# A change to a kernel

A Trainium2 kernel in raw Bass. Each change is traced through the code before it is run; then its result is given, and at the end why.

## The inputs

From the reference program:

~~~python
kernel_name = 'mk_gnn_ffn_d2_gnn_r32_04d515'
~~~

The reference program's inputs, by name, type and shape:

~~~text
x: float32 [256, 512]
src: int32 [8192]
dst: int32 [8192]
edge_type_2: int32 [8192]
edge_weight: float32 [8192]
L0_gnn_emb_1: float32 [512, 128]
L0_gnn_emb_2: float32 [512, 128]
L0_gnn_alpha_p: float32 [1]
L0_gnn_beta_p: float32 [1]
L0_ffn_router_w: float32 [16, 512]
L0_ffn_gate_w: float32 [16, 512, 1024]
L0_ffn_up_w: float32 [16, 512, 1024]
L0_ffn_down_w: float32 [16, 1024, 512]
L1_gnn_basis1: float32 [30, 512, 512]
L1_gnn_att1: float32 [2, 30]
L1_gnn_gate_w1: float32 [2, 512, 1]
L1_gnn_root1: float32 [512, 512]
L1_gnn_bias1: float32 [512]
L1_gnn_basis2: float32 [30, 512, 512]
L1_gnn_att2: float32 [2, 30]
L1_gnn_gate_w2: float32 [2, 512, 1]
L1_gnn_root2: float32 [512, 512]
L1_gnn_bias2: float32 [512]
L1_ffn_Wr: float32 [512, 8]
L1_ffn_W1: float32 [8, 512, 64]
L1_ffn_b1: float32 [8, 64]
L1_ffn_W2: float32 [8, 64, 512]
L1_ffn_b2: float32 [8, 512]
~~~

## The kernel

This version passes the check below. Parts that the changes do not touch are left out, as marked.

~~~python
from contextlib import ExitStack
import concourse.bass as bass
from concourse import mybir
F32 = mybir.dt.float32
BF16 = mybir.dt.bfloat16
I32 = mybir.dt.int32
ALU = mybir.AluOpType
ACT = mybir.ActivationFunctionType
AX = mybir.AxisListType
P = 128
N = 256
NT = N // P
H = 512
HC = H // P
E_EDGES = 8192
ECH = E_EDGES // P
ITERS = 5
NE, FF = 16, 1024
NR = NE + 4
CAP = 64
NB = 30
# ... lines 22 to 29 stand in the diff
_at = 0
for _name, _n in (("ident", P), ("before", P), ("ones", P), ("diag16", 16), ("block16", 8),
                  ("regroup", P),
                  ("earlier_expert", NE * NE), ("tie_order", NT * N), ("iota", N), ("slots", 2 * CAP)):
# ... lines 34 to 40 stand in the diff
class Chain:
    def __init__(self, eng, sem, base=0):
        self.eng, self.sem, self.base, self.n = eng, sem, base, 0
    def link(self, ins):
        self.n += 1
        ins.then_inc(self.sem, 1)
        self.eng.wait_ge(self.sem, self.base + self.n)
def build(nc, x_d, src_d, dst_d, type_d, ew_d, emb1_d, emb2_d, alpha_d, beta_d, rw_d, gate_d, up_d, down_d,
          basis1_d, att1_d, gw1_d, root1_d, bias1_d, basis2_d, att2_d, gw2_d, root2_d, bias2_d,
          wr_d, w1_d, b1_d, w2_d, b2_d, const_d, out_d):
    with ExitStack() as ctx:
        def sb(name, shape, dt=F32):
            return ctx.enter_context(nc.sbuf_tensor(name, shape, dt))
        def sem(name):
            return ctx.enter_context(nc.semaphore(name))
        bank = [ctx.enter_context(nc.psum_tensor(f"bank{i}", [P, 512], F32)) for i in range(8)]
        ring = sb("ring", [P, 6, 4096])
        wcomb = sb("wcomb", [P, 2 * WC, H])
        const = sb("const", [P, NCONST])
        def cst(name):
            a, b = CONST[name]
            return const[:, a:b]
        ident = cst("ident")
        iota_b = sb("iota_b", [P, N], BF16)
        zero_b = sb("zero_b", [P, 512], BF16)
# ... lines 66 to 68 left out
        CT = sb("CT", [P, 2, NT, N])
        attw = [sb(f"attw{l}", [P, BG, 2, 16]) for l in range(2)]
        atts = sb("atts", [P, 2, BG, 2])
        wstage = sb("wstage", [P, 2, H])
        root = sb("root", [P, HC, H])
        attb = [sb(f"attb{l}", [P, 2, NB]) for l in range(2)]
        rwT = sb("rwT", [P, HC, NR])
        bias = [sb(f"bias{l}", [P, H]) for l in range(2)]
        stat = sb("stat", [P, NT, 6])
        mv = sb("mv", [P, NT, 2])
        rstd = sb("rstd", [P, NT])
# ... lines 80 to 86 stand in the diff
        x12T = area[:, 5120:5632]
# ... lines 88 to 103 stand in the diff
        act1T = area[:, 1024:2048].rearrange("p (c n) -> p c n", c=HC)
        cmp = area[:, 2048:4096].bitcast(BF16).rearrange("p (t e s) -> p t e s", t=NT, e=E2)
        sgn = area[:, 4096:6144].bitcast(BF16).rearrange("p (t e s) -> p t e s", t=NT, e=E2)
        rw_sb = area[0:NR, 5632:6144]
        idx_i = sb("idx_i", [P, 3, ECH], I32)
        ew = sb("ew", [P, ECH])
        edge = sb("edge", [P, 7, ECH])
        wpart = sb("wpart", [P, 3, ECH], BF16)
        wr = sb("wr", [P, HC, E2])
        b1 = sb("b1", [P, E2 * F2])
        b2 = sb("b2", [E2, H])
# ... lines 115 to 118 left out
        den, rden, ra, rb = (sm(12 + 2 * i, 2) for i in range(4))
# ... lines 120 to 129 left out
        over = sm(848, 32).rearrange("p (t e) -> p t e", t=NT)
# ... lines 131 to 139 left out
        sig = sm(800, 16).rearrange("p (t e) -> p t e", t=NT)
# ... lines 141 to 151 stand in the diff
        basis_loaded = [sem(f"basis_loaded{q}") for q in range(2)]
# ... lines 153 to 164 left out
        attw_ready = sem("attw_ready")
        onehot_ready, onehot_scaled, onehot_used = sem("onehot_ready"), sem("onehot_scaled"), sem("onehot_used")
        combined = [sem(f"combined{q}") for q in range(2)]
# ... lines 168 to 170 left out
        late_loaded = [sem(f"late_loaded{n}") for n in range(WC - EARLY)]
        late_combined, late_staged, late_regrouped, late_copied = (
            sem(n) for n in ("late_combined", "late_staged", "late_regrouped", "late_copied"))
# ... lines 174 to 185 stand in the diff
        glog_done, gate_sig, gx_ready, YT_done, YT_copied, rgcn_done, rgcn_added = (
            sem(n) for n in ("glog_done", "gate_sig", "gx_ready", "YT_done", "YT_copied", "rgcn_done", "rgcn_added"))
# ... lines 188 to 193 left out
        over_counted, over_summed, over_flag = sem("over_counted"), sem("over_summed"), sem("over_flag")
        rest_loaded, rest_gate_up, rest_silu, rest_hid, rest_hidT, rest_hidT_copied, rest_down, rest_added = (
            sem(n) for n in ("rest_loaded", "rest_gate_up", "rest_silu", "rest_hid", "rest_hidT", "rest_hidT_copied",
# ... lines 197 to 202 stand in the diff
            def basis_chunk(basis_d, c, slots, loaded):
                for g in range(BG):
# ... lines 205 to 218 stand in the diff
                             gate_d[bass.ds(e, 1)].rearrange("e (c p) f -> p (e c) f", p=P)).then_inc(gate_loaded[q], 16)
                sp.dma_start(ring[:, u, :].rearrange("p (c f) -> p c f", c=HC),
                             up_d[bass.ds(e, 1)].rearrange("e (c p) f -> p (e c) f", p=P)).then_inc(up_loaded[q], 16)
            def expert_down(e, q):
# ... lines 223 to 228 stand in the diff
            expert_weights(1, 1)
            expert_down(1, 1)
            with sp.Fori(1, NE // 2) as i:
                for q in range(2):
                    sp.wait_ge(up_done, 2 * i + q - 1)
# ... lines 234 to 241 stand in the diff
                with sp.Fori(0, NE) as e:
                    sp.wait_ge(rest_added, e * NT + 1)
# ... lines 244 to 256 stand in the diff
                             w1_d[:, c * P:(c + 1) * P, :].rearrange("e p f -> p e f")).then_inc(ld_ffn, 16)
            sp.wait_ge(x_final, 1)
            sp.dma_start(out_d.rearrange("(t p) n -> p t n", p=P), x[:]).then_inc(stored, 16)
            sp.wait_ge(stored, 16)
        @block.gpsimd
        def _(pool):
# ... lines 263 to 287 stand in the diff
                    act.activation(rstd[:, t:t + 1], rstd[:, t:t + 1], ACT.Sqrt).then_inc(std_ready, 1)
# ... lines 289 to 295 stand in the diff
                act.copy(wstage[:, q], bank[3 + q][:]).then_inc(wstaged[q], 1)
            def keep(q, n):
# ... lines 298 to 351 stand in the diff
                for q in range(2):
# ... lines 353 to 358 stand in the diff
                with act.Fori(0, NE) as e:
                    for k in range(2 * NT):
                        act.wait_ge(rest_gate_up, e * 2 * NT + k + 1)
# ... lines 362 to 370 stand in the diff
                act.activation(gates, bank[7][:, 0:4], ACT.Sigmoid).then_inc(gate_sig, 1)
# ... lines 372 to 387 stand in the diff
            act.wait_ge(prob_copied, 1)
            act.wait_ge(pb_done, 1)
            for k, half in enumerate((range(E2 // 2, E2), range(E2 // 2))):
                wait(act, tied, k)
# ... lines 392 to 400 left out
        def _(dve):
            chain = Chain(dve, dve_chain)
            link = chain.link
            def layer_norm(n, finish_x=None):
                for t in range(NT):
                    if finish_x:
                        finish_x(t)
                    link(dve.bn_stats(stat[:, t], x[:, t]))
                    link(dve.bn_aggr(mv[:, t], stat[:, t]))
                    dve.tensor_scalar(rstd[:, t:t + 1], mv[:, t, 1:2], EPS, None, ALU.add).then_inc(var_ready, 1)
                    dve.wait_ge(std_ready, NT * (n - 1) + t + 1)
                    link(dve.reciprocal(rstd[:, t:t + 1], rstd[:, t:t + 1]))
                    dve.tensor_scalar(h[:, t], x[:, t], mv[:, t, 0:1], rstd[:, t:t + 1], ALU.subtract,
                                      ALU.mult).then_inc(normed, 1)
# ... lines 415 to 429 left out
            dve.wait_ge(ld_const, 16)
            link(dve.tensor_copy(iota_b[:], cst("iota")))
            def edge_onehots(i, first=False):
                for k in range(NOH):
                    ch = i * NOH + k
                    col = [edge[:, m, bass.ds(ch, 1)] for m in range(5)]
                    if not first:
# ... lines 437 to 446 stand in the diff
                    nb = BK[g] // 16
                    link(dve.tensor_tensor(attp[:, l, :, 0:nb], attb[l][:, :, 8 * g:8 * g + nb],
                                           cst("block16")[:, 0:nb].unsqueeze(1).broadcast_to([P, 2, nb]), ALU.mult))
# ... lines 450 to 470 stand in the diff
            link(dve.reciprocal(rinv, rsum))
            A = bank[0][:].rearrange("p (t s) -> p t s", t=NT)
            for t in range(NT):
                link(dve.scalar_tensor_tensor(V[:, t], sim_e[:, t], rinv[:, t:t + 1], A[:, t], ALU.mult, ALU.mult,
                                              accum_out=norm[:, t:t + 1]))
# ... lines 476 to 484 stand in the diff
            link(dve.reciprocal(rden, den))
            link(dve.tensor_scalar(ra, rden, alpha, None, ALU.mult))
            link(dve.tensor_scalar(rb, rden, beta, None, ALU.mult))
            for t in range(NT):
# ... lines 489 to 501 stand in the diff
# ... lines 502 to 505 left out
            dve.tensor_scalar(m1, m1, -1.0, None, ALU.mult).then_inc(rmax_ready, 1)
# ... lines 507 to 530 left out
            dve.tensor_reduce(over_n, over, AX.XY, ALU.add).then_inc(over_counted, 1)
            dve.wait_ge(over_summed, 1)
            dve.tensor_copy(flag[:], bank[7][0:1, 128:129]).then_inc(over_flag, 1)
            slots = cst("slots")
            def select(e, q):
                for t in range(NT):
                    dve.tensor_scalar(S[q][:, t], slots[:, 0:CAP], posm[:, t, bass.ds(e, 1)], None,
# ... lines 538 to 559 stand in the diff
# ... lines 560 to 563 left out
            dve.wait_ge(scattered, NE)
            for t in range(NT):
                link(dve.tensor_tensor(x[:, t], x[:, t], bank[t][:], ALU.add))
            with dve.If(dve.value_load(flag[:], min_val=0, max_val=NT * P * NE) > 0):
                dve.tensor_copy(small[:, 1022:1023], over_n).then_inc(rest_added, 1)
                with dve.Fori(0, NE) as e:
                    for t in range(NT):
                        for f in range(2):
                            k = 2 * t + f
# ... lines 573 to 579 stand in the diff
                dve.wait_ge(rest_added, NE * NT + 1)
            layer_norm(3)
            dve.wait_ge(ld_small, 16 * 5)
            for l in range(2):
                copy_hT(3 + l)
                dve.wait_ge(gate_sig, l + 1)
                for t in range(NT):
                    dve.tensor_scalar(gx[:, 0, t], h[:, t], gates[:, 2 * t:2 * t + 1], None,
                                      ALU.mult).then_inc(gx_ready, 1)
# ... lines 589 to 653 left out
        def _(pe):
            def mm(out, lhsT, rhs, start, stop):
                return pe.matmul(out, lhsT, rhs, start=start, stop=stop, skip_group_check=True)
# ... lines 657 to 662 left out
            def edges(ch, k):
                pe.wait_ge(onehot_ready, ch + 1)
# ... lines 665 to 673 stand in the diff
                    for j in range(4):
                        ins = mm(acc[32 * j:32 * j + 32, :], attw[l][0:BK[g], g].rearrange("p r i -> p (r i)"),
                                 ring[0:BK[g], slots[g // 2], (g % 2 * 4 + j) * H:(g % 2 * 4 + j + 1) * H],
                                 g == 0, g == BG - 1)
                return ins
            def combine_early(l, q, n):
                pe.wait_ge(basis_loaded[q], (n + 1) * 16 * BASIS_DMAS)
                wait(pe, wcopied[q], n)
                combine(l, (2 * q, 2 * q + 1), bank[3 + q]).then_inc(combined[q], 1)
# ... lines 683 to 702 stand in the diff
# ... lines 703 to 707 left out
# ... lines 708 to 746 stand in the diff
            for t in range(NT):
# ... lines 748 to 786 stand in the diff
# ... lines 787 to 789 left out
                wait(pe, hid_ready, e)
# ... lines 791 to 797 left out
# ... lines 798 to 807 stand in the diff
                for c in range(HC):
                    for f in range(2):
# ... lines 810 to 816 stand in the diff
            expert(0, 0, first=True)
# ... lines 818 to 825 left out
            with pe.If(pe.value_load(flag[:], min_val=0, max_val=NT * P * NE) > 0):
                with pe.Fori(0, NE) as e:
                    pe.wait_ge(rest_loaded, e * 48 + 48)
                    for t in range(NT):
                        for f in range(2):
                            k = 2 * t + f
                            for w, b in ((0, 2), (1, 3)):
                                for c in range(HC):
                                    ins = mm(bank[b][:], hT[:, c, t * P:(t + 1) * P],
                                             ring[:, w, c * FF + f * 512:c * FF + f * 512 + 512], c == 0, c == HC - 1)
# ... lines 836 to 842 stand in the diff
# ... lines 843 to 847 left out
# ... lines 848 to 858 stand in the diff
# ... lines 859 to 862 left out
                pe.wait_ge(ld_root, 16 * (l + 1))
# ... lines 864 to 866 left out
                ins.then_inc(root_used, 1)
# ... lines 868 to 874 stand in the diff
# ... lines 875 to 880 left out
# ... lines 881 to 900 stand in the diff
                ins = mm(bank[7][0:E2, 0:N], wr[:, c], hT[:, c], c == 0, c == HC - 1)
# ... lines 902 to 978 left out
~~~

## The check

Each version is built for the chip and then run in the instruction-level simulator with its race detector on. The run must end, and the outputs must be finite and agree with the reference within bounds. A version can fail by a data race, a semaphore race, a deadlock, NaN or inf, wrong values, a read of memory that it has not written, or a refusal by the build. The simulator fills memory that was never written with NaN and refuses most reads of bytes that still belong to an earlier tile. The race detector takes semaphore waits and drains, with what follows from them, as order. Queue order serves between TensorE's matmuls and transposes, except in the row-tile case below; on another engine it does not order a compute instruction's write after an earlier compute instruction's read, whatever the distance. It also counts as data races, when nothing orders them, two engines on one PSUM bank and 32-partition quadrant, reads included; two matmuls from different row tiles of one tiling mode into one bank and quadrant; and two Pool instructions in which different Q7 cores both read or both write the same 16 partitions, the cores being counted from each operand's start partition. A wait on an engine's compute instruction covers its earlier compute instructions. Most reads of SBUF or PSUM bytes last written under another tensor's name are refused, padding included.

## Change 1, to the kernel above

~~~diff
--- before.py
+++ after.py
@@ -22,8 +22,10 @@
 BK = [P, P, P, (NB - 24) * 16]
 BG = len(BK)
 WC = H // 64
-EARLY = WC // 2
-EPC = 8
+EARLY = 2
+EPAIRS = 3
+EPC = 12
+EFIRST = ECH - 2 * EPC * (EPAIRS - 1)
 E2, F2, C2 = 8, 64, 128
 EPS = 1e-5
 CONST = {}
@@ -34,7 +36,7 @@
     CONST[_name] = (_at, _at + _n)
     _at += _n
 NCONST = _at
-LIMIT = CAP
+LIMIT = 30
 def wait(eng, sem, value):
     if not (isinstance(value, int) and value <= 0):
         eng.wait_ge(sem, value)
@@ -80,7 +82,7 @@
         area = sb("area", [P, 4096 + 2048])
         small = sb("small", [P, 1024])
         NOH = 4
-        onehot = area[:, 0:NOH * 6 * N // 2].bitcast(BF16).rearrange("p (q k n) -> p q k n", q=NOH, k=6)
+        onehot = area[:, 0:NOH * 5 * N // 2].bitcast(BF16).rearrange("p (q k n) -> p q k n", q=NOH, k=5)
         emb = area[:, 3072:4096].rearrange("p (k c d) -> p k c d", k=2, c=HC)
         sim_e = area[:, 4096:4608].rearrange("p (t s) -> p t s", t=NT)
         lrelu = area[:, 4608:5120].rearrange("p (t s) -> p t s", t=NT)
@@ -88,16 +90,16 @@
         V = area[:, 0:512].rearrange("p (t s) -> p t s", t=NT)
         VT = area[:, 512:1024].rearrange("p (t s) -> p t s", t=NT)
         inb = area[:, 1024:2048].rearrange("p (t n) -> p t n", t=NT)
-        Csb = area[:, 2048:3072].rearrange("p (t r s) -> p t r s", t=NT, r=2)
         out5 = area[:, 3072:5120].rearrange("p (q t n) -> p q t n", q=2, t=NT)
-        xg = [area[:, 256 * q:256 * q + 256].rearrange("p (c s) -> p c s", c=HC) for q in range(2)]
-        S = [area[:, 512 + 128 * q:640 + 128 * q].rearrange("p (t s) -> p t s", t=NT) for q in range(2)]
-        SW = [area[:, 768 + 256 * q:1024 + 256 * q].rearrange("p (t s) -> p t s", t=NT) for q in range(2)]
-        ST = [area[:, 1280 + 256 * q:1536 + 256 * q] for q in range(2)]
+        xg = [area[:, 512 * q:512 * q + 256].rearrange("p (c s) -> p c s", c=HC) for q in range(2)]
+        ST = [area[:, 512 * q + 256:512 * q + 512] for q in range(2)]
+        S = [area[:, 1024 + 128 * q:1152 + 128 * q].rearrange("p (t s) -> p t s", t=NT) for q in range(2)]
+        SW = [area[:, 1280 + 256 * q:1536 + 256 * q].rearrange("p (t s) -> p t s", t=NT) for q in range(2)]
         sg = area[:, 1792:2304]
         hid = [area[:, 2304 + 512 * q:2816 + 512 * q] for q in range(2)]
         hidT = [area[:, 3328 + 512 * q:3840 + 512 * q] for q in range(2)]
         y = [area[:, 4352 + 512 * q:4864 + 512 * q] for q in range(2)]
+        count_onehot = area[:, 5376:6144].bitcast(BF16).rearrange("p (q k n) -> p q k n", q=2, k=3)
         gx = area[:, 0:2048].rearrange("p (r t n) -> p r t n", r=2, t=NT)
         YT = area[:, 2048:4096].rearrange("p (c n) -> p c n", c=WC)
         act1 = area[:, 0:1024].rearrange("p (t n) -> p t n", t=NT)
@@ -141,11 +143,11 @@
         tie = sm(816, 16).rearrange("p (t e) -> p t e", t=NT)
         sel = sm(832, 16).rearrange("p (t e) -> p t e", t=NT)
         SLOT = [(4, 5, 0), (1, 2, 3)]
-        LATE = [((4, 5), 4), ((0, 1), 4), ((2, 3), 4), ((4, 5), 4)]
+        LATE = [((4, 5), (0, 1), (2, 3))[n % 3] for n in range(WC - EARLY)]
         def w1v():
-            return ring[:, 0, 0:2048].rearrange("p (c n) -> p c n", c=HC)
+            return ring[:, 4, 0:2048].rearrange("p (c n) -> p c n", c=HC)
         def w2v():
-            return ring[:, 0, 2048:4096].rearrange("p (c n) -> p c n", c=HC)
+            return ring[:, 4, 2048:4096].rearrange("p (c n) -> p c n", c=HC)
         ld_const, ld_x, ld_edges, ld_emb, ld_ab, ld_rw, ld_att, ld_small, ld_root, ld_ffn = (
             sem(n) for n in ("ld_const", "ld_x", "ld_edges", "ld_emb", "ld_ab", "ld_rw", "ld_att", "ld_small",
                              "ld_root", "ld_ffn"))
@@ -174,12 +176,11 @@
         root_used = sem("root_used")
         ab_ready = sem("ab_ready")
         V_ready, VT_done, VT_copied = sem("V_ready"), sem("VT_done"), sem("VT_copied")
-        C_copied, CT_done, CT_copied = sem("C_copied"), sem("CT_done"), sem("CT_copied")
+        count_ready, count_used, CT_copied = sem("count_ready"), sem("count_used"), sem("CT_copied")
         step_done, step_added = sem("step_done"), sem("step_added")
         router_done, rmax_ready, rexp_done, mask_ready, pos_done, routed = (
             sem(n) for n in ("router_done", "rmax_ready", "rexp_done", "mask_ready", "pos_done", "routed"))
-        S_ready, xg_done, xg_copied, ST_done, ST_copied = (
-            sem(n) for n in ("S_ready", "xg_done", "xg_copied", "ST_done", "ST_copied"))
+        S_ready, gathered, gather_copied = (sem(n) for n in ("S_ready", "gathered", "gather_copied"))
         gate_done, up_done, silu_done, hid_ready, hidT_done, hidT_copied, down_done, y_copied, scattered = (
             sem(n) for n in ("gate_done", "up_done", "silu_done", "hid_ready", "hidT_done", "hidT_copied",
                              "down_done", "y_copied", "scattered"))
@@ -197,6 +198,9 @@
                              "rest_down", "rest_added"))
         stored = sem("stored")
         block = ctx.enter_context(nc.Block())
+        CPE = ECH // NE
+        def step_bank(k, t):
+            return bank[((6, 7), (5, 0))[k % 2][t]][:]
         BASIS_DMAS = BG
         @block.sync
         def _(sp):
@@ -205,14 +209,19 @@
                     rows = basis_d[8 * g:8 * g + BK[g] // 16, bass.ds(c * 64, 64), :]
                     sp.dma_start(ring[0:BK[g], slots[g // 2], g % 2 * 4 * H:(g % 2 + 1) * 4 * H],
                                  rows.rearrange("b (i j) o -> b i (j o)", j=4)).then_inc(loaded, 16)
+            for k, e_d in enumerate((src_d, dst_d, type_d)):
+                sp.dma_start(idx_i[:, k], e_d.rearrange("(p c) -> p c", p=P)).then_inc(ld_edges, 16)
+            sp.dma_start(ew[:], ew_d.rearrange("(p c) -> p c", p=P)).then_inc(ld_edges, 16)
+            sp.dma_start(const[:], const_d).then_inc(ld_const, 16)
+            sp.dma_start(x[:], x_d.rearrange("(t p) n -> p t n", p=P)).then_inc(ld_x, 16)
+            for k, e_d in enumerate((emb1_d, emb2_d)):
+                sp.dma_start(emb[:, k], e_d.rearrange("(c p) d -> p c d", p=P)).then_inc(ld_emb, 16)
             for q in range(2):
                 basis_chunk(basis1_d, q, (2 * q, 2 * q + 1), basis_loaded[q])
-            for basis_d, first, end, before in ((basis1_d, 1, WC // 2, 0), (basis2_d, 0, EARLY // 2, WC // 2)):
-                with sp.Fori(first, end) as i:
-                    for q in range(2):
-                        sp.wait_ge(combined[q], i + before)
-                        basis_chunk(basis_d, 2 * i + q, (2 * q, 2 * q + 1), basis_loaded[q])
-            sp.dma_start(root[:], root1_d.rearrange("(c p) n -> p c n", p=P)).then_inc(ld_root, 16)
+            with sp.Fori(1, WC // 2) as i:
+                for q in range(2):
+                    sp.wait_ge(combined[q], i)
+                    basis_chunk(basis1_d, 2 * i + q, (2 * q, 2 * q + 1), basis_loaded[q])
             def expert_weights(e, q):
                 g, u, d = SLOT[q]
                 sp.dma_start(ring[:, g, :].rearrange("p (c f) -> p c f", c=HC),
@@ -223,6 +232,10 @@
                 sp.dma_start(ring[:, SLOT[q][2], :].rearrange("p (c n) -> p c n", c=FF // P),
                              down_d[bass.ds(e, 1)].rearrange("e (c p) n -> p (e c) n", p=P)).then_inc(down_loaded[q], 16)
             expert_weights(0, 0)
+            for i in range(EARLY // 2):
+                for q in range(2):
+                    sp.wait_ge(combined[q], WC // 2 + i)
+                    basis_chunk(basis2_d, 2 * i + q, (2 * q, 2 * q + 1), basis_loaded[q])
             sp.wait_ge(combined[0], (WC + EARLY) // 2)
             expert_down(0, 0)
             sp.wait_ge(combined[1], (WC + EARLY) // 2)
@@ -234,8 +247,14 @@
                     expert_weights(2 * i + q, q)
                     sp.wait_ge(down_done, 2 * i + q - 1)
                     expert_down(2 * i + q, q)
+            sp.dma_start(root[:], root1_d.rearrange("(c p) n -> p c n", p=P)).then_inc(ld_root, 16)
+            for l, b_d in enumerate((bias1_d, bias2_d)):
+                sp.dma_start(bias[l][:], b_d.unsqueeze(0).broadcast_to([P, H])).then_inc(ld_small, 16)
+            sp.dma_start(wr[:], wr_d.rearrange("(c p) e -> p c e", p=P)).then_inc(ld_small, 16)
+            sp.dma_start(b1[:], b1_d.rearrange("e f -> (e f)").unsqueeze(0).broadcast_to([P, E2 * F2])).then_inc(ld_small, 16)
+            sp.dma_start(b2[:], b2_d).then_inc(ld_small, 16)
             sp.wait_ge(up_done, NE - 1)
-            basis_chunk(basis2_d, EARLY, LATE[0][0], late_loaded[0])
+            basis_chunk(basis2_d, EARLY, LATE[0], late_loaded[0])
             sp.wait_ge(scattered, NE)
             sp.wait_ge(over_flag, 1)
             with sp.If(sp.value_load(flag[:], min_val=0, max_val=NT * P * NE) > 0):
@@ -244,13 +263,13 @@
                     for k, (w_d, n) in enumerate(((gate_d, HC), (up_d, HC), (down_d, FF // P))):
                         sp.dma_start(ring[:, k, :].rearrange("p (c f) -> p c f", c=n),
                                      w_d[bass.ds(e, 1)].rearrange("e (c p) f -> p (e c) f", p=P)).then_inc(rest_loaded, 16)
-            basis_chunk(basis2_d, EARLY + 1, LATE[1][0], late_loaded[1])
-            sp.wait_ge(root_used, 1)
-            sp.dma_start(root[:], root2_d.rearrange("(c p) n -> p c n", p=P)).then_inc(ld_root, 16)
-            basis_chunk(basis2_d, EARLY + 2, LATE[2][0], late_loaded[2])
-            sp.wait_ge(late_combined, 1)
-            basis_chunk(basis2_d, EARLY + 3, LATE[3][0], late_loaded[3])
-            sp.wait_ge(late_combined, 2)
+            for n in range(1, WC - EARLY):
+                if n == 3:
+                    sp.wait_ge(root_used, 1)
+                    sp.dma_start(root[:], root2_d.rearrange("(c p) n -> p c n", p=P)).then_inc(ld_root, 16)
+                wait(sp, late_combined, n - 2)
+                basis_chunk(basis2_d, EARLY + n, LATE[n], late_loaded[n])
+            sp.wait_ge(late_combined, 4)
             sp.dma_start(w2v(), w2_d.rearrange("e f n -> (e f) n").rearrange("(c p) n -> p c n", p=P)).then_inc(ld_ffn, 16)
             for c in range(HC):
                 sp.dma_start(w1v()[:, c].rearrange("p (e f) -> p e f", e=E2),
@@ -263,25 +282,13 @@
             pool.memset(zero_b[:], 0.0).then_inc(zeros_set, 1)
         @block.scalar
         def _(act):
-            for k, e_d in enumerate((src_d, dst_d, type_d)):
-                act.dma_start(idx_i[:, k], e_d.rearrange("(p c) -> p c", p=P)).then_inc(ld_edges, 16)
-            act.dma_start(ew[:], ew_d.rearrange("(p c) -> p c", p=P)).then_inc(ld_edges, 16)
-            act.dma_start(const[:], const_d).then_inc(ld_const, 16)
             for l, a_d in enumerate((att1_d, att2_d)):
                 act.dma_start(attb[l][:], a_d.unsqueeze(0).broadcast_to([P, 2, NB])).then_inc(ld_att, 16)
-            act.dma_start(x[:], x_d.rearrange("(t p) n -> p t n", p=P)).then_inc(ld_x, 16)
-            for k, e_d in enumerate((emb1_d, emb2_d)):
-                act.dma_start(emb[:, k], e_d.rearrange("(c p) d -> p c d", p=P)).then_inc(ld_emb, 16)
             act.dma_start(alpha, alpha_d.unsqueeze(0).broadcast_to([P, 1])).then_inc(ld_ab, 16)
             act.dma_start(beta, beta_d.unsqueeze(0).broadcast_to([P, 1])).then_inc(ld_ab, 16)
             act.dma_start(rw_sb[0:NE], rw_d).then_inc(ld_rw, 16)
             for l, g_d in enumerate((gw1_d, gw2_d)):
                 act.dma_start(rw_sb[NE + 2 * l:NE + 2 * l + 2], g_d.rearrange("r n a -> r (n a)")).then_inc(ld_rw, 16)
-            for l, b_d in enumerate((bias1_d, bias2_d)):
-                act.dma_start(bias[l][:], b_d.unsqueeze(0).broadcast_to([P, H])).then_inc(ld_small, 16)
-            act.dma_start(wr[:], wr_d.rearrange("(c p) e -> p c e", p=P)).then_inc(ld_small, 16)
-            act.dma_start(b1[:], b1_d.rearrange("e f -> (e f)").unsqueeze(0).broadcast_to([P, E2 * F2])).then_inc(ld_small, 16)
-            act.dma_start(b2[:], b2_d).then_inc(ld_small, 16)
             def ln_sqrt(n):
                 for t in range(NT):
                     act.wait_ge(var_ready, NT * (n - 1) + t + 1)
@@ -289,7 +296,7 @@
             def scale_onehots(ch, k):
                 act.wait_ge(onehot_ready, ch + 1)
                 for m in (1, 2):
-                    ins = act.mul(onehot[:, k, 3 + m], onehot[:, k, 1], edge[:, 4 + m, bass.ds(ch, 1)])
+                    ins = act.mul(onehot[:, k, 2 + m], onehot[:, k, 1], edge[:, 4 + m, bass.ds(ch, 1)])
                 ins.then_inc(onehot_scaled, 1)
             def stage(q, n):
                 act.wait_ge(combined[q], n + 1)
@@ -298,54 +305,61 @@
                 act.wait_ge(regrouped[q], n + 1)
                 act.copy(wcomb[:, bass.ds(n * 2 + q, 1), :].rearrange("p a n -> p (a n)"),
                          bank[3 + q][:]).then_inc(wcopied[q], 1)
-            def weights_and_edges(i, first=False, last=False):
+            def weights_and_edges(i):
                 for q in range(2):
-                    for k in range(EPC // 2 if last and q else EPC):
-                        scale_onehots((2 * i + q) * EPC + EPC // 2 + k, k % NOH)
+                    for k in range(EPC):
+                        scale_onehots(EFIRST + (2 * i - 2 + q) * EPC + k, k % NOH)
                     stage(q, i)
-                    if q == 1:
-                        keep(0, i)
-                    elif not first:
-                        keep(1, i - 1)
-            for k in range(EPC // 2):
+                    keep(1 - q, i - 1 + q)
+            for k in range(NOH):
                 scale_onehots(k, k)
-            weights_and_edges(0, first=True)
             ln_sqrt(1)
+            for k in range(NOH):
+                scale_onehots(NOH + k, k)
             act.wait_ge(logits_done, 1)
             act.mul(lrelu, bank[5][:].rearrange("p (t s) -> p t s", t=NT), 0.2).then_inc(scaled_done, 1)
+            for k in range(NOH):
+                scale_onehots(2 * NOH + k, k)
             act.wait_ge(nmax_ready, 1)
             for t in range(NT):
                 act.activation(sim_e[:, t], lrelu[:, t], ACT.Exp, bias=nmax[:, t:t + 1],
                                accum_out=rsum[:, t:t + 1]).then_inc(exp_done, 1)
             act.wait_ge(ld_ab, 32)
             act.activation(small[:, 0:2], small[:, 0:2], ACT.Exp).then_inc(ab_ready, 1)
-            with act.Fori(1, WC // 2 - 1) as i:
+            stage(0, 0)
+            for k in range(3 * NOH, EFIRST):
+                scale_onehots(k, k % NOH)
+            stage(1, 0)
+            keep(0, 0)
+            with act.Fori(1, EPAIRS) as i:
                 weights_and_edges(i)
-            weights_and_edges(WC // 2 - 1, last=True)
-            keep(1, WC // 2 - 1)
-            for q in range(2):
-                stage(q, WC // 2)
-                keep(q, WC // 2)
+            stage(0, EPAIRS)
+            keep(1, EPAIRS - 1)
+            keep(0, EPAIRS)
+            stage(1, EPAIRS)
+            keep(1, EPAIRS)
             ln_sqrt(2)
-            stage(0, WC // 2 + 1)
-            keep(0, WC // 2 + 1)
+            stage(0, WC // 2)
+            keep(0, WC // 2)
             act.wait_ge(rmax_ready, 1)
             for t in range(NT):
                 act.activation(rexp[:, t], RL[:, t], ACT.Exp, bias=m1[:, t:t + 1]).then_inc(rexp_done, 1)
-            stage(1, WC // 2 + 1)
-            keep(1, WC // 2 + 1)
-            def copy_xg(e, q):
-                act.wait_ge(xg_done, e + 1)
-                act.copy(xg[q], bank[5][:, 0:HC * CAP].rearrange("p (c s) -> p c s", c=HC)).then_inc(xg_copied, 1)
+            stage(1, WC // 2)
+            keep(1, WC // 2)
+            def copy_gathered(e, q):
+                act.wait_ge(gathered, e + 1)
+                act.copy(area[:, 512 * q:512 * q + 512], bank[5][:]).then_inc(gather_copied, 1)
             def expert(e, q, last=False):
                 act.wait_ge(gate_done, e + 1)
                 wait(act, hid_ready, e)
                 act.activation(sg, bank[2][:], ACT.Silu).then_inc(silu_done, 1)
                 if not last:
-                    copy_xg(e + 1, 1 - q)
+                    copy_gathered(e + 1, 1 - q)
+                act.wait_ge(hidT_done, e + 1)
+                act.copy(hidT[q], bank[2][:]).then_inc(hidT_copied, 1)
                 act.wait_ge(down_done, e + 1)
                 act.copy(y[q], bank[4][:]).then_inc(y_copied, 1)
-            copy_xg(0, 0)
+            copy_gathered(0, 0)
             expert(0, 0)
             expert(1, 1)
             with act.Fori(1, NE // 2 - 1) as i:
@@ -353,6 +367,9 @@
                     expert(2 * i + q, q)
             expert(NE - 2, 0)
             expert(NE - 1, 1, last=True)
+            act.wait_ge(count_used, ECH)
+            for t in range(NT):
+                act.copy(CT[:, :, t], bank[6 + t][:].rearrange("p (r s) -> p r s", r=2)).then_inc(CT_copied, 1)
             act.wait_ge(scattered, NE)
             act.wait_ge(over_flag, 1)
             with act.If(act.value_load(flag[:], min_val=0, max_val=NT * P * NE) > 0):
@@ -362,9 +379,9 @@
                         act.activation(sg, bank[2][:], ACT.Silu).then_inc(rest_silu, 1)
             def late_copies(n):
                 act.wait_ge(late_combined, n + 1)
-                act.copy(wstage[:, 0], bank[LATE[n][1]][:]).then_inc(late_staged, 1)
+                act.copy(wstage[:, 0], bank[4][:]).then_inc(late_staged, 1)
                 act.wait_ge(late_regrouped, n + 1)
-                act.copy(wcomb[:, WC + EARLY + n], bank[LATE[n][1]][:]).then_inc(late_copied, 1)
+                act.copy(wcomb[:, WC + EARLY + n], bank[4][:]).then_inc(late_copied, 1)
             ln_sqrt(3)
             for l in range(2):
                 act.wait_ge(glog_done, l + 1)
@@ -372,16 +389,12 @@
                 act.wait_ge(gate_sig, l + 1)
                 for t in range(NT):
                     act.mul(gx[:, 1, t], h[:, t], gates[:, 2 * t + 1:2 * t + 2]).then_inc(gx_ready, 1)
-                if l == 1:
-                    late_copies(3)
+                late_copies(3 * l)
                 for k in (1, 3):
-                    if l == 0 and k == 1:
-                        late_copies(0)
                     act.wait_ge(YT_done, 4 * l + k + 1)
                     act.copy(YT[:, 2 * k:2 * k + 2], bank[k][:].rearrange("p (c n) -> p c n", c=2)).then_inc(YT_copied, 1)
-                if l == 0:
-                    late_copies(1)
-                    late_copies(2)
+                late_copies(3 * l + 1)
+                late_copies(3 * l + 2)
             ln_sqrt(4)
             act.wait_ge(pnm_ready, 1)
             act.activation(prow[:], bank[7][0:E2, 0:N], ACT.Exp, bias=pnm, accum_out=psum_).then_inc(pexp_done, 1)
@@ -437,10 +450,11 @@
                         dve.wait_ge(onehot_used, ch - (NOH - 1))
                     dve.tensor_scalar(onehot[:, k, 1], iota_b[:], col[1], None, ALU.is_equal)
                     dve.tensor_scalar(onehot[:, k, 0], iota_b[:], col[0], None, ALU.is_equal)
-                    dve.tensor_scalar(onehot[:, k, 2], iota_b[:], col[1], col[2], ALU.is_equal, ALU.mult)
-                    dve.tensor_scalar(onehot[:, k, 3], iota_b[:], col[1], col[4], ALU.is_equal,
+                    dve.tensor_scalar(onehot[:, k, 2], iota_b[:], col[1], col[4], ALU.is_equal,
                                       ALU.mult).then_inc(onehot_ready, 1)
             edge_onehots(0, first=True)
+            dve.wait_ge(ld_x, 16)
+            layer_norm(1)
             dve.wait_ge(ld_att, 32)
             for l in range(2):
                 for g in range(BG):
@@ -450,21 +464,18 @@
                     link(dve.tensor_reduce(atts[:, l, g], attp[:, l, :, 0:nb], AX.X, ALU.add))
                 dve.tensor_tensor(attw[l][:], cst("diag16").unsqueeze(1).unsqueeze(1).broadcast_to([P, BG, 2, 16]),
                                   atts[:, l].unsqueeze(3).broadcast_to([P, BG, 2, 16]), ALU.mult).then_inc(attw_ready, 1)
-            AHEAD = 2 * EPC // NOH + 1
-            for i in range(1, AHEAD):
-                edge_onehots(i)
-            dve.wait_ge(ld_x, 16)
-            layer_norm(1)
             copy_hT(1)
+            edge_onehots(1)
             dve.wait_ge(x12_done, 1)
             dve.tensor_copy(x12T, bank[7][:]).then_inc(x12_copied, 1)
             dve.wait_ge(rwT_done, 1)
             dve.tensor_copy(rwT[:], bank[6][:, 0:HC * NR].rearrange("p (c e) -> p c e", c=HC)).then_inc(rwT_copied, 1)
+            edge_onehots(2)
             dve.wait_ge(scaled_done, 1)
             link(dve.tensor_tensor(lrelu, lrelu, bank[5][:].rearrange("p (t s) -> p t s", t=NT), ALU.max))
             link(dve.tensor_reduce(rmax, lrelu, AX.X, ALU.max))
             dve.tensor_scalar(nmax, rmax, -1.0, None, ALU.mult).then_inc(nmax_ready, 1)
-            with dve.Fori(AHEAD, ECH // NOH) as i:
+            with dve.Fori(3, ECH // NOH) as i:
                 edge_onehots(i)
             dve.wait_ge(exp_done, NT)
             dve.wait_ge(onehot_used, ECH)
@@ -476,9 +487,6 @@
             for t in range(NT):
                 d = V[:, t, t * P:(t + 1) * P]
                 dve.tensor_tensor(d, d, ident, ALU.add).then_inc(V_ready, 1)
-            for t in range(NT):
-                link(dve.tensor_copy(Csb[:, t, 1], bank[1 + t][:, N:2 * N]))
-                dve.tensor_tensor(Csb[:, t, 0], bank[1 + t][:, 0:N], Csb[:, t, 1], ALU.subtract).then_inc(C_copied, 1)
             dve.wait_ge(ab_ready, 1)
             link(dve.tensor_tensor(ab, alpha, beta, ALU.add))
             link(dve.tensor_scalar(den, norm, alpha, ab, ALU.mult, ALU.add))
@@ -489,13 +497,10 @@
                 link(dve.tensor_scalar(inb[:, t], h[:, t], rb[:, t:t + 1], None, ALU.mult))
             dve.wait_ge(VT_done, 1)
             dve.tensor_copy(VT, bank[5][:].rearrange("p (t s) -> p t s", t=NT)).then_inc(VT_copied, 1)
-            for r in range(2):
-                dve.wait_ge(CT_done, r + 1)
-                dve.tensor_copy(CT[:, r], bank[1 + r][:].rearrange("p (t s) -> p t s", t=NT)).then_inc(CT_copied, 1)
             for k in range(ITERS):
                 for t in range(NT):
                     dve.wait_ge(step_done, NT * k + t + 1)
-                    dve.scalar_tensor_tensor(out5[:, k % 2, t], bank[6 + t][:], ra[:, t:t + 1], inb[:, t],
+                    dve.scalar_tensor_tensor(out5[:, k % 2, t], step_bank(k, t), ra[:, t:t + 1], inb[:, t],
                                              ALU.mult, ALU.add).then_inc(step_added, 1)
             dve.wait_ge(step_added, NT * ITERS)
             layer_norm(2, lambda t: link(dve.tensor_tensor(x[:, t], x[:, t], out5[:, (ITERS - 1) % 2, t], ALU.add)))
@@ -538,22 +543,24 @@
                                       ALU.is_equal).then_inc(S_ready, 1)
                     dve.tensor_scalar(SW[q][:, t], slots, posm[:, t, bass.ds(e, 1)], ce[:, t, bass.ds(e, 1)],
                                       ALU.is_equal, ALU.mult).then_inc(S_ready, 1)
-            def copy_ST(e, q):
-                dve.wait_ge(ST_done, e + 1)
-                dve.tensor_copy(ST[q], bank[6][:, 0:N]).then_inc(ST_copied, 1)
+            def count_onehots(ch, k):
+                col = [edge[:, m, bass.ds(ch, 1)] for m in range(4)]
+                wait(dve, count_used, ch - 1)
+                dve.tensor_scalar(count_onehot[:, k, 0], iota_b[:], col[1], None, ALU.is_equal)
+                dve.tensor_scalar(count_onehot[:, k, 1], iota_b[:], col[0], col[3], ALU.is_equal, ALU.mult)
+                dve.tensor_scalar(count_onehot[:, k, 2], iota_b[:], col[0], col[2], ALU.is_equal,
+                                  ALU.mult).then_inc(count_ready, 1)
             def expert(e, q, last=False):
+                for k in range(2):
+                    count_onehots(e * CPE + k, k)
                 if not last:
                     select(e + 1, 1 - q)
                 dve.wait_ge(silu_done, e + 1)
                 dve.wait_ge(up_done, e + 1)
                 dve.tensor_tensor(hid[q], sg, bank[3][:], ALU.mult).then_inc(hid_ready, 1)
-                if not last:
-                    wait(dve, scattered, e)
-                    copy_ST(e + 1, 1 - q)
-                dve.wait_ge(hidT_done, e + 1)
-                dve.tensor_copy(hidT[q], bank[7][:]).then_inc(hidT_copied, 1)
+                for k in range(2, CPE):
+                    count_onehots(e * CPE + k, k % 2)
             select(0, 0)
-            copy_ST(0, 0)
             expert(0, 0)
             expert(1, 1)
             with dve.Fori(1, NE // 2 - 1) as i:
@@ -573,7 +580,7 @@
                             dve.wait_ge(rest_silu, e * 2 * NT + k + 1)
                             dve.tensor_tensor(hid[0], sg, bank[3][:], ALU.mult).then_inc(rest_hid, 1)
                             dve.wait_ge(rest_hidT, e * 2 * NT + k + 1)
-                            dve.tensor_copy(hidT[0], bank[7][:]).then_inc(rest_hidT_copied, 1)
+                            dve.tensor_copy(hidT[0], bank[2][:]).then_inc(rest_hidT_copied, 1)
                         dve.wait_ge(rest_down, e * NT + t + 1)
                         dve.scalar_tensor_tensor(x[:, t], bank[4][:], ce_over[:, t, bass.ds(e, 1)], x[:, t],
                                                  ALU.mult, ALU.add).then_inc(rest_added, 1)
@@ -665,9 +672,8 @@
                 pe.wait_ge(onehot_scaled, ch + 1)
                 for t in range(NT):
                     lhsT = onehot[:, k, 0, t * P:(t + 1) * P]
-                    mm(bank[1 + t][:], lhsT, onehot[:, k, 1:3].rearrange("p a n -> p (a n)"), False, False)
                     for m in range(3):
-                        ins = mm(bank[0][:, t * N:(t + 1) * N], lhsT, onehot[:, k, 3 + m], False, False)
+                        ins = mm(bank[0][:, t * N:(t + 1) * N], lhsT, onehot[:, k, 2 + m], False, False)
                 ins.then_inc(onehot_used, 1)
             def combine(l, slots, acc):
                 for g in range(BG):
@@ -683,20 +689,17 @@
             def regroup(q, n):
                 pe.wait_ge(wstaged[q], n + 1)
                 mm(bank[3 + q][:], cst("regroup"), wstage[:, q], True, True).then_inc(regrouped[q], 1)
-            def weights_and_edges(i, first=False):
+            def weights_and_edges(i):
                 for q in range(2):
                     for k in range(EPC):
-                        edges((2 * i + q) * EPC + k, k % NOH)
-                    combine_early(0, q, i)
-                    if q == 1:
-                        regroup(0, i)
-                    elif not first:
-                        regroup(1, i - 1)
+                        if k == EPC - NOH:
+                            combine_early(0, q, i)
+                            regroup(1 - q, i - 1 + q)
+                        edges(EFIRST + (2 * i - 2 + q) * EPC + k, k % NOH)
             pe.wait_ge(zeros_set, 1)
-            for k in range(3):
-                mm(bank[k][:], zero_b[:, 0:P], zero_b[:], True, False)
-            pe.wait_ge(attw_ready, 2)
-            weights_and_edges(0, first=True)
+            mm(bank[0][:], zero_b[:, 0:P], zero_b[:], True, False)
+            for k in range(NOH):
+                edges(k, k)
             transpose_h(1)
             pe.wait_ge(hT_copied, NT)
             pe.wait_ge(ld_emb, 32)
@@ -708,39 +711,42 @@
             for c in range(HC):
                 ins = pe.transpose(bank[6][:, c * NR:(c + 1) * NR], rw_sb[:, c * P:(c + 1) * P], ident[0:NR, 0:NR])
             ins.then_inc(rwT_done, 1)
+            for k in range(NOH):
+                edges(NOH + k, k)
             pe.wait_ge(x12_copied, 1)
             for t in range(NT):
                 ins = mm(bank[5][:, t * N:(t + 1) * N], x12T[:, t * P:(t + 1) * P], x12T[:, N:2 * N], True, True)
             ins.then_inc(logits_done, 1)
-            with pe.Fori(1, WC // 2) as i:
+            pe.wait_ge(attw_ready, 2)
+            combine_early(0, 0, 0)
+            for k in range(2 * NOH, EFIRST):
+                if k == EFIRST - NOH:
+                    combine_early(0, 1, 0)
+                    regroup(0, 0)
+                edges(k, k % NOH)
+            with pe.Fori(1, EPAIRS) as i:
                 weights_and_edges(i)
-            combine_early(1, 0, WC // 2)
-            regroup(1, WC // 2 - 1)
+            combine_early(0, 0, EPAIRS)
+            regroup(1, EPAIRS - 1)
             pe.wait_ge(V_ready, NT)
             for s in range(NT):
                 for t in range(NT):
                     ins = pe.transpose(bank[5][:, s * N + t * P:s * N + (t + 1) * P], V[:, t, s * P:(s + 1) * P], ident)
             ins.then_inc(VT_done, 1)
-            regroup(0, WC // 2)
-            combine_early(1, 1, WC // 2)
-            pe.wait_ge(C_copied, NT)
-            for r in range(2):
-                for d in range(NT):
-                    for t in range(NT):
-                        ins = pe.transpose(bank[1 + r][:, d * N + t * P:d * N + (t + 1) * P],
-                                           Csb[:, t, r, d * P:(d + 1) * P], ident)
-                ins.then_inc(CT_done, 1)
+            regroup(0, EPAIRS)
             pe.wait_ge(VT_copied, 1)
             for k in range(ITERS):
-                if k:
-                    pe.wait_ge(step_added, NT * k)
-                for t in range(NT):
-                    for s in range(NT):
+                if k == 2:
+                    combine_early(0, 1, EPAIRS)
+                for s in range(NT):
+                    wait(pe, step_added, NT * (k - 1) + s + 1)
+                    for t in range(NT):
                         cur = h[:, s] if k == 0 else out5[:, (k - 1) % 2, s]
-                        ins = mm(bank[6 + t][:], VT[:, s, t * P:(t + 1) * P], cur, s == 0, s == NT - 1)
-                    ins.then_inc(step_done, 1)
-            regroup(1, WC // 2)
-            combine_early(1, 0, WC // 2 + 1)
+                        ins = mm(step_bank(k, t), VT[:, s, t * P:(t + 1) * P], cur, s == 0, s == NT - 1)
+                        if s == NT - 1:
+                            ins.then_inc(step_done, 1)
+            regroup(1, WC // 2 - 1)
+            combine_early(1, 0, WC // 2)
             transpose_h(2)
             pe.wait_ge(hT_copied, 2 * NT)
             pe.wait_ge(rwT_copied, 1)
@@ -748,39 +754,43 @@
                 for c in range(HC):
                     ins = mm(bank[7][:, t * NE:(t + 1) * NE], hT[:, c, t * P:(t + 1) * P], rwT[:, c, 0:NE], c == 0, c == HC - 1)
             ins.then_inc(router_done, 1)
-            regroup(0, WC // 2 + 1)
-            combine_early(1, 1, WC // 2 + 1)
+            regroup(0, WC // 2)
+            combine_early(1, 1, WC // 2)
             pe.wait_ge(mask_ready, 1)
             mm(bank[7][:, 64:64 + NE], cst("before"), mask[:, 0], True, True)
             mm(bank[7][:, 64 + NE:64 + 2 * NE], cst("before"), mask[:, 1], True, False)
             mm(bank[7][:, 64 + NE:64 + 2 * NE], cst("ones"), mask[:, 0], False, True).then_inc(pos_done, 1)
             pe.wait_ge(over_counted, 1)
             mm(bank[7][0:1, 128:129], over_n, cst("ones")[:, 0:1], True, True).then_inc(over_summed, 1)
-            for t in range(NT):
-                mm(bank[t][:], zero_b[:, 0:P], zero_b[:], True, False)
+            pe.wait_ge(over_flag, 1)
+            for b in (0, 1, 6, 7):
+                mm(bank[b][:], zero_b[:, 0:P], zero_b[:], True, False)
             def gather(e, q):
                 pe.wait_ge(S_ready, 4 * (e + 1))
-                wait(pe, xg_copied, e)
+                wait(pe, gather_copied, e)
                 for c in range(HC):
                     for s in range(NT):
                         ins = mm(bank[5][:, c * CAP:(c + 1) * CAP], h[:, s, c * P:(c + 1) * P], S[q][:, s],
                                  s == 0, s == NT - 1)
-                ins.then_inc(xg_done, 1)
-                wait(pe, ST_copied, e)
-                for t in range(NT):
-                    ins = pe.transpose(bank[6][:, t * P:(t + 1) * P], SW[q][:, t], ident)
-                ins.then_inc(ST_done, 1)
+                for t in range(NT):
+                    ins = pe.transpose(bank[5][:, N + t * P:N + (t + 1) * P], SW[q][:, t], ident)
+                ins.then_inc(gathered, 1)
+            def count_edges(e, first, end):
+                for k in range(first, end):
+                    pe.wait_ge(count_ready, e * CPE + k + 1)
+                    for t in range(NT):
+                        ins = mm(bank[6 + t][:], count_onehot[:, k % 2, 0, t * P:(t + 1) * P],
+                                 count_onehot[:, k % 2, 1:3].rearrange("p r n -> p (r n)"), False, False)
+                    ins.then_inc(count_used, 1)
             def scatter(e, q):
                 pe.wait_ge(y_copied, e + 1)
-                pe.wait_ge(ST_copied, e + 1)
                 for t in range(NT):
                     ins = mm(bank[t][:], ST[q][:, t * P:(t + 1) * P], y[q], False, False)
                 ins.then_inc(scattered, 1)
             def expert(e, q, first=False, last=False):
                 g, u, d = SLOT[q]
                 pe.wait_ge(gate_loaded[q], 16 * (e // 2 + 1) if isinstance(e, int) else (e - q) * 8 + 16)
-                pe.wait_ge(xg_copied, e + 1)
-                wait(pe, silu_done, e)
+                pe.wait_ge(gather_copied, e + 1)
                 for c in range(HC):
                     for f in range(2):
                         ins = mm(bank[2][64 * f:64 * f + 64, :], xg[q][:, c], ring[:, g, c * FF + f * 512:c * FF + f * 512 + 512],
@@ -798,10 +808,10 @@
                 if not last:
                     gather(e + 1, 1 - q)
                 pe.wait_ge(hid_ready, e + 1)
-                wait(pe, hidT_copied, e)
                 for c in range(HC):
-                    ins = pe.transpose(bank[7][:, c * P:(c + 1) * P], hid[q][:, c * P:(c + 1) * P], ident)
+                    ins = pe.transpose(bank[2][:, c * P:(c + 1) * P], hid[q][:, c * P:(c + 1) * P], ident)
                 ins.then_inc(hidT_done, 1)
+                count_edges(e, 0, 2)
                 pe.wait_ge(down_loaded[q], 16 * (e // 2 + 1) if isinstance(e, int) else (e - q) * 8 + 16)
                 pe.wait_ge(hidT_copied, e + 1)
                 wait(pe, y_copied, e)
@@ -810,7 +820,8 @@
                         ins = mm(bank[4][64 * f:64 * f + 64, :], hidT[q][:, c * P + 64 * f:c * P + 64 * f + 64],
                                  ring[:, d, (f * HC + c) * H:(f * HC + c + 1) * H], c == 0, c == HC - 1)
                 ins.then_inc(down_done, 1)
-            regroup(1, WC // 2 + 1)
+                count_edges(e, 2, CPE)
+            regroup(1, WC // 2)
             gather(0, 0)
             for q in range(2):
                 pe.wait_ge(wcopied[q], (WC + EARLY) // 2)
@@ -836,7 +847,7 @@
                             ins.then_inc(rest_gate_up, 1)
                             pe.wait_ge(rest_hid, e * 2 * NT + k + 1)
                             for c in range(HC):
-                                ins = pe.transpose(bank[7][:, c * P:(c + 1) * P], hid[0][:, c * P:(c + 1) * P], ident)
+                                ins = pe.transpose(bank[2][:, c * P:(c + 1) * P], hid[0][:, c * P:(c + 1) * P], ident)
                             ins.then_inc(rest_hidT, 1)
                             pe.wait_ge(rest_hidT_copied, e * 2 * NT + k + 1)
                             pe.wait_ge(rest_added, e * NT + t + 1)
@@ -848,11 +859,12 @@
             def combine_late(n):
                 pe.wait_ge(late_loaded[n], 16 * BASIS_DMAS)
                 wait(pe, late_copied, n)
-                combine(1, LATE[n][0], bank[LATE[n][1]]).then_inc(late_combined, 1)
+                combine(1, LATE[n], bank[4]).then_inc(late_combined, 1)
             def regroup_late(n):
                 pe.wait_ge(late_staged, n + 1)
-                mm(bank[LATE[n][1]][:], cst("regroup"), wstage[:, 0], True, True).then_inc(late_regrouped, 1)
+                mm(bank[4][:], cst("regroup"), wstage[:, 0], True, True).then_inc(late_regrouped, 1)
             pe.wait_ge(ld_small, 16 * 5)
+            pe.wait_ge(CT_copied, NT)
             for l in range(2):
                 transpose_h(3 + l)
                 pe.wait_ge(hT_copied, (3 + l) * NT)
@@ -868,7 +880,6 @@
                 combine_late(3 * l)
                 pe.wait_ge(gx_ready, 4 * (l + 1))
                 wait(pe, YT_copied, 4 * l)
-                pe.wait_ge(CT_copied, 2)
                 for k in range(WC // 2):
                     for c in (2 * k, 2 * k + 1):
                         for s in range(NT):
@@ -881,20 +892,33 @@
                     ins.then_inc(YT_done, 1)
                     if k == 0:
                         regroup_late(3 * l)
+                combine_late(3 * l + 1)
+                pe.wait_ge(YT_copied, 4 * (l + 1))
                 if l == 0:
-                    combine_late(1)
-                pe.wait_ge(YT_copied, 4 * (l + 1))
-                if l == 1:
-                    pe.wait_ge(late_copied, WC - EARLY)
-                for t in range(NT):
-                    for c in range(WC):
-                        ins = mm(bank[5 + t][:], YT[:, c, t * P:(t + 1) * P], wcomb[:, l * WC + c], False, c == WC - 1)
-                    ins.then_inc(rgcn_done, 1)
-                    if l == 0 and t == 0:
-                        regroup_late(1)
-                if l == 0:
+                    for t in range(NT):
+                        for c in range(WC):
+                            ins = mm(bank[5 + t][:], YT[:, c, t * P:(t + 1) * P], wcomb[:, c], False, c == WC - 1)
+                        ins.then_inc(rgcn_done, 1)
+                        if t == 0:
+                            regroup_late(1)
                     combine_late(2)
                     regroup_late(2)
+                else:
+                    def add(t, first, end):
+                        for c in range(first, end):
+                            ins = mm(bank[5 + t][:], YT[:, c, t * P:(t + 1) * P], wcomb[:, WC + c], False, c == WC - 1)
+                        return ins
+                    add(0, 0, WC - 4)
+                    regroup_late(4)
+                    add(1, 0, WC - 4)
+                    combine_late(5)
+                    pe.wait_ge(late_copied, WC - EARLY - 1)
+                    add(0, WC - 4, WC - 1)
+                    regroup_late(5)
+                    add(1, WC - 4, WC - 1)
+                    pe.wait_ge(late_copied, WC - EARLY)
+                    for t in range(NT):
+                        add(t, WC - 1, WC).then_inc(rgcn_done, 1)
             transpose_h(5)
             pe.wait_ge(hT_copied, 5 * NT)
             for c in range(HC):
~~~

### Trace

1. Hunks in order.
- Constants: EARLY=2, EPAIRS=3, EPC=12, EFIRST=64-48=16, LIMIT 64 -> 30.
- `onehot` goes from 6 to 5 planes; `area` is re-laid for xg/ST/S/SW; `count_onehot` is added; `Csb` goes.
- LATE now has six entries over ring slots (4,5),(0,1),(2,3); w1v/w2v move to slot 4.
- Semaphores: C_copied/CT_done and the xg/ST pairs go; count_ready, count_used, gathered, gather_copied arrive.
- `step_bank` is added (banks 6,7 / 5,0).
- sp: input loads move here, basis and late loops are reshaped.
- act: weights/edges schedule, gathered copy, hidT copy, CT copy.
- dve: onehot order, count onehots.
- pe: the same schedule, counts into banks 6,7, hidT in bank 2, late combines in bank 4.

2. Edge chunks. PE runs `edges` 0..3, 4..7, 8..15, then `EFIRST + (2 * i - 2 + q) * EPC + k`: i=1 gives 16..39, i=2 gives 40..63. ACT scales 0..3, 4..7, 8..11, 12..15, then the same ranges. DVE makes groups 0, 1, 2, then 3..15. Does DVE group 2 stall? Chunk 8 needs `onehot_used` >= 5, and PE runs 4..7 before `x12_copied`. Chunk 12 needs 9; PE reaches chunk 8 after `combine_early(0, 0, 0)`, whose `attw_ready` DVE gave earlier. All 64 are covered, without a cycle.

3. Early combines. Is `wcopied` met for (q=0, n=1)? `keep(0, 0)` precedes ACT's loop, and its regroup was issued in PE's 8..15 stretch. At i=1, q=1, `combine_early(0,1,1)` needs `keep(1,0)`, which follows `stage(0,1)`; that needs only combined[0]>=2, already issued. The tail runs n=3, then n=4 with l=1. Totals are 5 per q, equal to (8+2)/2. sp loads basis2 chunks 0,1 after `combined[q]` >= 4, and slot 0 is taken by `expert_down(0, 0)` after 5. This closes.

4. Diffusion steps. k=1 writes banks 5 and 0. Bank 5 held VT, closed by `pe.wait_ge(VT_copied, 1)`; bank 0 held A, read before `V_ready`. At k=2, s=0 waits `step_added` >= 3, so banks 6,7 have both been read (values 1,2). At k=3 the wait is 5, past k=1's 3,4. For out5, s=1 at k=1 waits 2, which is the write of out5[0, 1]. Ordered.

5. `area` during the experts: xg/ST 0:1024, S 1024:1280, SW 1280:1792, sg 1792:2304, hid to 3328, hidT to 4352, y to 5376, count_onehot 768 words to 6144. There is no overlap. Old readers of 5376:6144 are x12T (PE, through logits_done to scaled_done) and rw_sb (PE, through rwT_done, on which DVE waits). `area[:, 512 * q:512 * q + 512]` takes the bank 5 layout of xg then ST: 256+256 columns, matching.

6. Bank 2 now holds both gate and hidT, and `wait(pe, silu_done, e)` is removed. Can the next gate matmul hit ACT's read? PE waits `hidT_copied, e + 1` before the down matmuls of e, hence before the gate of e+1. The transposes wait `hid_ready`, which DVE gives after `silu_done`. Closed by those two waits.

7. Counts. For e=0: chunks 0,1 do not wait, chunk 2 waits count_used>=1, chunk 3 waits 2. PE uses 0,1 after the hidT transposes and 2,3 after down. For e=1: chunk 4 waits 3, chunk 5 waits 4. PE's last counts of e=0 need count_ready 3 and 4, which DVE gives after hid, so nothing circles. The last expert ends at 64=ECH, which ACT awaits. CT[p, r, t, s] keeps col1 on partitions and col0 free, as the transposed form had. Plane r=0 needs edge column 3 to be 1-type; the lines filling `edge` are left out, so this stays unjudged. Banks 6,7 are zeroed after `over_flag`, and PE waits CT_copied before the late layers.

8. LIMIT=30. Its use is in left-out lines. Its former value CAP and the names `over`, `over_n`, `flag`, `ce_over` suggest a per-expert capacity, with tokens beyond it going to the `If` blocks. With 256 tokens and 16 experts, top-2 routing gives 512/16 = 32 on average, so some expert must exceed 30. Top-1 averages 16, and overflow would depend on the draw. The router's top-k is not printed, but a limit put just under 32 points to the branch being taken. That branch needs its own trace.

9. sp inside the branch: for e, `sp.wait_ge(rest_added, e * NT + 1)`, then three loads into ring slots 0,1,2. e=0 needs 1, given by DVE's `small[:, 1022:1023]` copy; e=1 needs 3; e=15 needs 31. After issuing e=15's loads the loop ends and no line waits for 33; only DVE has `dve.wait_ge(rest_added, NE * NT + 1)`.

10. What follows on sp? `for n in range(1, WC - EARLY)`: at n=1, `wait(sp, late_combined, n - 2)` has value -1 and emits nothing, then `basis_chunk(basis2_d, EARLY + n, LATE[n], late_loaded[n])` writes slots (0,1). n=2 has value 0 and writes slots (2,3), again with no wait. Expert 15's gate, up and down weights are in slots 0,1,2, still landing or about to be read by PE. The Trainium skill's DMA page says two DMAs through one queue are not ordered and that the completion semaphore is the order available. So DMA write against DMA write, and DMA write against PE read, are unordered. Does the old text carry the same gap? It does, `EARLY + 1` into (0,1), but with LIMIT = CAP the branch may never have been entered. If `flag` is 0, the wait on `scattered` >= 16 covers slots 0..3 and the gap does not matter.

11. Remaining branch parts. hidT in bank 2: transposes follow `rest_hid`, and the next gate matmul follows `rest_hidT_copied`. Late chunk n=3 reuses (4,5) after late_combined>=1; n=4 after 2; n=5 after 3; w1/w2 enter slot 4 after 4, when chunk 3 is consumed. Late bank 4: each combine waits `late_copied` >= n. ACT's order 0,1,2,3,4,5 matches PE's, and `late_copied` 5 then 6 guard wcomb 14 and 15. All good.

12. Weighing. The regular path is ordered throughout. The lowered LIMIT very probably opens the overflow branch, and there sp overwrites slots 0..2 with basis2 chunks, unordered with expert 15's loads and matmuls. Once the branch is taken the race holds on every schedule; wrong values would follow from it. The remaining doubts are the unseen top-k and edge column 3. The forecast is a data race on `ring`.

Verdict before the run: it fails with a data race (chance of passing: 25 in 100).

### Result

The version failed with a data race.

~~~text
RaceCondition: Single-core race (core 0)
WRITE(ring) without proper synchronization with prior op WRITE(ring) that updates rest_loaded to 736, but this WRITE only waited on rest_loaded >= 720. Both are SDMA packets (numbered per (queue, engine) ring, over the whole run, in the order their producers registered them): prior is packets on HWDGE queue of SP (qSPDynamicHW) engines 0,1,2,3,4,5,6,7,8,9,10,11,12,13,14,15 (#151 on engine 0); current is packets on HWDGE queue of SP (qSPDynamicHW) engines 0,1,2,3,4,5,6,7 (#154 on engine 0): the two DMAs spray these bytes over their engines differently (or the simulator does not know which engin [cut]
Prior Instruction I-212 :  SP DMACopy out=[dt.float32@ring_set:[[24576, 128], [1024, 4], [1, 1024]], R64[SP_bcreg0_lo:SP_bcreg0_hi]] in=[dt.float32@in_L0_ffn_gate_w_dram_set:R[SP_tmp_210][[1024, 128], [131072, 4], [1, 1024]], R64[SP_bcreg0_lo:SP_bcreg0_hi]] queue=qSPDynamicHW mode=Copy oob_is_err=True cce_op=AluOpType.bypass single_packet=False ant_dge_precooked=True  update:S[rest_loaded]+=16
Current Instruction I-218 :  SP DMACopy out=[dt.float32@ring_set:[[24576, 128], [1, 1], [1, 2048]]] in=[dt.float32@in_L1_gnn_basis2_dram_set+98304:[[262144, 8], [2048, 16], [1, 2048]]] queue=qSPDynamicHW mode=Copy oob_is_err=True cce_op=AluOpType.bypass single_packet=False ant_dge_precooked=False  update:S[late_loaded1]+=16
~~~

## Trying a fix

Steps 9 and 10 found this: 736 is 15 * 48 + 16, expert 15's gate load into slot 0; current is `late_loaded1`'s basis2 chunk, which knows only 720. The repair must hold sp in the branch until `rest_added` reaches 33, covering slots 0, 1, 2.

~~~diff
--- before.py
+++ after.py
@@ -264,4 +264,5 @@
                         sp.dma_start(ring[:, k, :].rearrange("p (c f) -> p c f", c=n),
                                      w_d[bass.ds(e, 1)].rearrange("e (c p) f -> p (e c) f", p=P)).then_inc(rest_loaded, 16)
+                sp.wait_ge(rest_added, NE * NT + 1)
             for n in range(1, WC - EARLY):
                 if n == 3:
~~~

The count reaches 1 + 16 * 2 = 33 only after PE has waited for all 768 of `rest_loaded` and DVE for the last `rest_down`, so loads and reads of slots 0, 1 and 2 are over. The wait sits inside the `If`, so an untaken branch cannot hang, and nothing in the branch needs a later sp load. What remains is a fault hidden in the late layers or wrong values from left-out lines; both look less likely than a pass. Chance of passing: 86 in 100.

The patched version passed the check.

The pass confirms the added wait: both the loads and PE's reads of expert 15 are over before slots 0, 1 and 2 are refilled, though it was not run on a chip. The patch cures the fault. It gives up, in the taken branch, the overlap of basis2 chunks 3 and 4 with expert 15. Moving the `root_used` wait up to n == 1 would likely serve too, but would also hold sp there when the branch is not taken.

## Why change 1 failed

The deciding rule is the one on the Trainium skill's DMA page: DMAs on one queue do not order each other's writes; the completion semaphore does. By that page a chip could be harmed (not run): the basis write can land before the gate load or under PE's reads.

The passing kernel had the same gap for slots 0 and 1; `LIMIT = CAP` likely kept the branch closed. Its slot 2 write waited `root_used`.

The trace in hindsight. The forecast was right, and steps 9 and 10 decided it. Step 8 rested on left-out lines: top-2 was a guess, and the use of `LIMIT` is not printed; I-212, which lies inside the branch, settles that it was entered. Step 7 left edge column 3 open; the patched version passes the check with the same counts, so that doubt closes for these inputs. Step 10's overlap of slots 1 and 2 and of PE's reads is not named in the message and was not tested alone; the added wait covers them as well.

To carry over. When a constant that gates a runtime branch is changed, trace that branch's last trip, and check that the DMAs issued after its loop wait for the final loads and readers of the buffer slots they reuse, since one queue does not order DMA writes.
